# A change to a kernel

A Trainium2 kernel in raw Bass. Each change is traced through the code before it is run; then its result is given, and at the end why.

## The inputs

From the reference program:

~~~python
kernel_name = 'mk_recurrent_d2_jaxref_r8_cbd5b3'
~~~

The reference program's inputs, by name, type and shape:

~~~text
L0_attn_hidden_states: float32 [2, 1024, 128]
L0_attn_Wq: float32 [128, 128]
L0_attn_bq: float32 [128]
L0_attn_Wk: float32 [128, 128]
L0_attn_bk: float32 [128]
L0_attn_Wv: float32 [128, 128]
L0_attn_bv: float32 [128]
L0_attn_Wo: float32 [128, 128]
L0_attn_bo: float32 [128]
L0_attn_rel_emb: float32 [257, 8]
L0_attn_M: float32 [16, 8, 8]
L0_attn_z: float32 [16, 8]
L0_attn_gate_alpha: float32 []
L0_ffn_gate_w: float32 [32, 128]
L0_ffn_gate_bias: float32 [32]
L0_ffn_w_gate: float32 [32, 64, 128]
L0_ffn_w_up: float32 [32, 64, 128]
L0_ffn_w_down: float32 [32, 128, 64]
L0_ffn_sh_gate: float32 [128, 128]
L0_ffn_sh_up: float32 [128, 128]
L0_ffn_sh_down: float32 [128, 128]
L1_attn_Wqkv: float32 [128, 384]
L1_attn_Wproj: float32 [128, 128]
L1_attn_lambda_q1: float32 [64]
L1_attn_lambda_k1: float32 [64]
L1_attn_lambda_q2: float32 [64]
L1_attn_lambda_k2: float32 [64]
L1_ffn_Wqkv: float32 [6, 128, 3072]
L1_ffn_q_scale: float32 [6, 64]
L1_ffn_k_scale: float32 [6, 64]
L1_ffn_Wo: float32 [6, 1024, 128]
L1_ffn_ln_g: float32 [6, 128]
L1_ffn_ln_b: float32 [6, 128]
L1_ffn_W1: float32 [6, 128, 682]
L1_ffn_b1: float32 [6, 682]
L1_ffn_W2: float32 [6, 341, 128]
L1_ffn_b2: float32 [6, 128]
~~~

## The kernel

This version passes the check below. Parts that the changes do not touch are left out, as marked.

~~~python
from contextlib import ExitStack
import concourse.bass as bass
from concourse import mybir
F32 = mybir.dt.float32
BF16 = mybir.dt.bfloat16
ALU = mybir.AluOpType
ACT = mybir.ActivationFunctionType
AX = mybir.AxisListType
P = 128
B, S, D = 2, 1024, 128
T = B * S
NT = T // P
CH = 512
NC = T // CH
ST = S // P
LN2 = 0.6931471805599453
LN_EPS = 1e-5
HD = 8
# ... lines 19 to 22 left out
QPART = (0, 0, 1, 1, 0, 2)
KPART = (0, 1, 0, 1, 2, 0)
# ... lines 25 to 27 left out
    def __init__(self, eng, sem, start=0, per=0, turn=None):
        self.eng, self.sem, self.n, self.per, self.turn, self.start = eng, sem, start, per, turn, start
# ... lines 30 to 50 left out
    def sb(self, name, shape, dt=F32):
        return self.ctx.enter_context(self.nc.sbuf_tensor(f"{self.name}_{name}", shape, dt))
    def ps(self, name, shape, dt=F32):
        return self.ctx.enter_context(self.nc.psum_tensor(f"{self.name}_{name}", shape, dt))
    def sem(self, name):
        self.sems.append(self.nc.alloc_semaphore(f"{self.name}_{name}"))
        return self.sems[-1]
    def block(self):
        return self.ctx.enter_context(self.nc.Block())
def stage_norm(nc, name, ident, xT, xnT, x_dram=None, ident_dram=None):
    with Stage(nc, name) as st:
# ... lines 62 to 65 left out
        ps = st.ps("turned", [P, 8, CH])
        loaded, tokens_turned, tokens_ready = st.sem("loaded"), st.sem("tokens_turned"), st.sem("tokens_ready")
        var_ready, std_ready, normed = st.sem("var_ready"), st.sem("std_ready"), st.sem("normed")
        turned, chain = st.sem("turned"), st.sem("chain")
# ... lines 70 to 76 left out
        def _(pe):
            if x_dram is not None:
                pe.wait_ge(loaded, 32)
            for n in range(NT):
                src = x[:, n, :] if x_dram is not None else xT[:, n * P:(n + 1) * P]
# ... lines 82 to 90 left out
        def _(act):
            for c in range(NC):
                act.wait_ge(tokens_turned, c + 1)
                if x_dram is not None:
                    dst = xT[:, c * CH:(c + 1) * CH]
                else:
                    dst = x[:, 4 * c:4 * c + 4, :].rearrange("p n d -> p (n d)")
# ... lines 98 to 121 left out
def split_parts(link, dve, src, hi, mid, lo, r1, r2):
    link(dve.tensor_copy(hi, src))
    link(dve.tensor_tensor(r1, src, hi, ALU.subtract))
    link(dve.tensor_copy(mid, r1))
    link(dve.tensor_tensor(r2, r1, mid, ALU.subtract))
    link(dve.tensor_copy(lo, r2))
def stage_project0(nc, d, xT, xnT, qT, vaug):
    with Stage(nc, "proj0") as st:
# ... lines 130 to 137 left out
        parts = st.sb("parts", [P, 4, 3, T], BF16)
        r1, r2 = st.sb("r1", [P, T]), st.sb("r2", [P, T])
        qpos, qneg = st.sb("qpos", [P, T]), st.sb("qneg", [P, T])
        bound = st.sb("bound", [H0, T], BF16)
        ones = st.sb("ones", [P, S], BF16)
        ps = st.ps("qkv", [P, 8, CH])
        loaded, mm_done, copied, chain = st.sem("loaded"), st.sem("mm_done"), st.sem("copied"), st.sem("chain")
        v_mm, split_done, stored = st.sem("v_mm"), st.sem("split_done"), st.sem("stored")
# ... lines 146 to 148 left out
        NLOAD = 9
        @block.sync
        def _(sp):
# ... lines 152 to 158 left out
            for v in range(3):
                sp.dma_start(d["kp"][v, 0:B * H0, KROWS, :], ones[0:B * H0, :]).then_inc(stored, 16)
                n += 1
            for v in range(3):
                for h in range(0, 4, 2):
                    sp.dma_start(d["kp"][v, B * H0 + h:B * H0 + h + 2, :, :].rearrange("h r s -> (h r) s"),
                                 ones[0:2 * (KROWS + 1), :]).then_inc(stored, 16)
                    n += 1
            for h in range(0, 8, 2):
                sp.dma_start(d["qp"][B * H0 + h:B * H0 + h + 2, :, :].rearrange("h r s -> (h r) s"),
                             ones[0:2 * (KROWS + 1), :]).then_inc(stored, 16)
                n += 1
            sp.wait_ge(rel_split, 1)
            for blk in range(NPACK):
                sp.dma_start(d["relp"][blk * HD:(blk + 1) * HD, :], relparts[:, KPART[blk], :]).then_inc(stored, 16)
# ... lines 174 to 176 left out
            for v in range(4):
                sp.wait_ge(split_done, v + 1)
                for blk in range(NPACK):
                    part = (QPART if v == 0 else KPART)[blk]
                    for b in range(B):
                        pack = d["qp"] if v == 0 else d["kp"][v - 1]
                        dst = pack[b * H0:(b + 1) * H0, blk * HD:(blk + 1) * HD, :]
                        sp.dma_start(dst, parts[:, v, part, b * S:(b + 1) * S]).then_inc(stored, 16)
# ... lines 185 to 193 left out
        def _(pe):
            pe.wait_ge(loaded, 16 * NLOAD)
            for c in range(NC):
                cols = xnT[:, c * CH:(c + 1) * CH]
                if c >= 2:
                    pe.wait_ge(copied, 2 * c - 2)
# ... lines 200 to 206 left out
            pe.wait_ge(copied, 2 * NC)
# ... lines 208 to 213 left out
        def _(act):
            for c in range(NC):
                act.wait_ge(mm_done, 2 * c + 1)
                act.activation(qT[:, c * CH:(c + 1) * CH], ps[:, 2 * (c % 2), :], ACT.Identity,
                               bias=bq[:, 0:1]).then_inc(copied, 1)
                act.wait_ge(mm_done, 2 * c + 2)
                act.activation(kT[:, 0, c * CH:(c + 1) * CH], ps[:, 2 * (c % 2) + 1, :], ACT.Identity,
                               bias=bk[:, 0:1]).then_inc(copied, 1)
# ... lines 222 to 225 left out
        def _(dve):
            link = Chain(dve, chain)
            dve.memset(ones[:], 1.0).then_inc(ones_ready, 1)
            dve.memset(vaug[:], 1.0).then_inc(v_copied, 1)
            dve.wait_ge(loaded, 16 * NLOAD)
# ... lines 231 to 236 left out
            dve.wait_ge(copied, 2 * NC)
# ... lines 238 to 241 left out
            for v in range(4):
# ... lines 243 to 245 left out
                src = qT[:] if v == 0 else kT[:, v - 1, :]
# ... lines 247 to 293 left out
def stage_attention0(nc, d, vaug, ident):
    with Stage(nc, "attn0") as st:
# ... lines 296 to 312 left out
        stored = [st.sem("stored0"), st.sem("stored1")]
# ... lines 314 to 317 left out
        qk_done, rel_added, exp_done = st.sem("qk_done"), st.sem("rel_added"), st.sem("exp_done")
# ... lines 319 to 325 left out
        def _(sp):
# ... lines 327 to 331 left out
            def load_km(bh, slot):
                for r in first_row:
                    sp.dma_start(km[r:r + KROWS + 1, slot, :], d["kp"][0, bh, :, :]).then_inc(km_loaded[slot], 16)
# ... lines 335 to 346 left out
            def store(n, slot):
                sp.wait_ge(out_copied, n + 2)
                for quad in range(4):
                    e, c = quad // 2, quad % 2
                    sp.dma_start(d["o0"][2 * n + e, :, c * CH:(c + 1) * CH],
                                 ob[32 * quad:32 * quad + HD + 1, slot, :]).then_inc(stored[slot], 16)
# ... lines 353 to 355 left out
            def next_ka(g, p):
                sp.wait_ge(qk_done, GP * UNITS0 * g + UNITS0 * (p + 1) + 1)
# ... lines 358 to 371 left out
            with sp.Fori(0, NG // 2) as it:
                for s in range(2):
                    g = 2 * it + s
                    sp.wait_ge(qk_done, GP * UNITS0 * g + 1)
# ... lines 376 to 402 left out
        def _(pool):
            def copy_values(n, slot):
                pool.tensor_copy(vh[:, slot, :, :, 0:HD + 1], vaug[:, bass.ds(2 * n, 2), :, :]).then_inc(v_copied, 1)
# ... lines 406 to 415 left out
        def _(pe):
# ... lines 417 to 445 left out
            def turn_rows(g, p):
# ... lines 447 to 449 left out
                pe.transpose(ps[0:2 * ST, MAXB + pos % MAXRING, 0:P], mcol[:, p % 2, 0, :], ident[:]).then_inc(rows_turned, 1)
# ... lines 451 to 473 left out
            def scores(g, s, p, a):
# ... lines 475 to 490 left out
                mm.then_inc(qk_done, 1)
# ... lines 492 to 503 left out
            pe.sem_inc(qk_done, 1)
# ... lines 505 to 534 left out
        def _(act):
# ... lines 536 to 543 left out
            with act.Fori(0, NG // 2) as it:
                for s in range(2):
# ... lines 546 to 561 left out
                    for p in range(GP):
                        for a in range(UNITS0):
# ... lines 564 to 567 left out
                            else:
                                act.wait_ge(qk_done, GP * UNITS0 * g + unit + 2)
# ... lines 570 to 580 left out
        def _(dve):
# ... lines 582 to 595 left out
            def add_rel(g, p, a):
# ... lines 597 to 604 left out
                dve.wait_ge(qk_done, GP * UNITS0 * g + unit + 2)
# ... lines 606 to 630 left out
def stage_combine0(nc, d, xT, sT):
    with Stage(nc, "comb0") as st:
# ... lines 633 to 647 left out
        def _(sp):
            sp.dma_start(qT[:], d["x_stash"][1]).then_inc(q_back, 16)
            for b in range(B):
                rows = d["o0"][b * H0:(b + 1) * H0, :, :]
                sp.dma_start(num[:, b * S:(b + 1) * S], rows[:, 0:HD, :]).then_inc(sums, 16)
                sp.dma_start(den[:, b * S:(b + 1) * S],
                             rows[:, HD:HD + 1, :].broadcast_to((H0, HD, S))).then_inc(sums, 16)
            for dst, src in ((wo, d["woT"]), (bo, d["bo"]), (mrep, d["mrep"]), (z, d["z"]), (blk, d["headblk"])):
                sp.dma_start(dst[:], src).then_inc(weights, 16)
# ... lines 657 to 708 left out
def stage_route(nc, d, xnT):
    with Stage(nc, "route") as st:
# ... lines 711 to 715 left out
        ident = st.sb("ident", [P, P])
# ... lines 717 to 719 left out
        loaded, logits, scored, weighted = st.sem("loaded"), st.sem("logits"), st.sem("scored"), st.sem("weighted")
        turned, copied, stored, chain = st.sem("turned"), st.sem("copied"), st.sem("stored"), st.sem("chain")
        block = st.block()
        @block.sync
        def _(sp):
            sp.dma_start(gw[:], d["gate_wT"]).then_inc(loaded, 16)
            sp.dma_start(gb[:], d["gate_bias"].partition_broadcast(P)).then_inc(loaded, 16)
            sp.dma_start(ident[:], d["ident"]).then_inc(loaded, 16)
            sp.wait_ge(copied, 4)
# ... lines 729 to 731 left out
        def _(pe):
            pe.wait_ge(loaded, 48)
# ... lines 734 to 737 left out
            for n in range(NT):
                mm = pe.transpose(psT[:, n // 4, (n % 4) * P:(n % 4 + 1) * P], pick[:, n, :], ident[:])
                if n % 4 == 3:
                    mm.then_inc(turned, 1)
        @block.scalar
        def _(act):
            act.wait_ge(logits, 1)
            act.activation(score[:].rearrange("p a b -> p (a b)"), ps[:], ACT.Sigmoid).then_inc(scored, 1)
            for c in range(4):
                act.wait_ge(turned, c + 1)
                act.copy(cT[:, c * CH:(c + 1) * CH], psT[:, c, :]).then_inc(copied, 1)
        @block.vector
        def _(dve):
            link = Chain(dve, chain)
            dve.wait_ge(scored, 1)
            dve.wait_ge(loaded, 48)
# ... lines 754 to 781 left out
def stage_experts(nc, d, xnT, sT, xT):
    NP = E_ // 2
    with Stage(nc, "moe") as st:
# ... lines 785 to 790 left out
        loaded = [st.sem("loaded0"), st.sem("loaded1")]
# ... lines 792 to 799 left out
        def _(sp):
            def load(src, slot):
                sp.dma_start(w[:, slot, :, :], src).then_inc(loaded[slot], 16)
            def load_weights(i, slot):
                for e in range(2):
                    row = d["combineT"][bass.ds(2 * i + e, 1), :]
                    sp.dma_start(cb[e * EI:(e + 1) * EI, slot, :],
                                 row.broadcast_to((EI, T))).then_inc(cb_loaded[slot], 16)
# ... lines 808 to 819 left out
        def _(pe):
# ... lines 821 to 830 left out
            pe.wait_ge(loaded[0], 16)
# ... lines 832 to 835 left out
            pe.wait_ge(loaded[1], 16)
            up(1, 0, 4)
            down(0, 3, 3, first=True)
            with pe.Fori(0, NP // 2 - 1) as i:
                for s in range(2):
# ... lines 841 to 845 left out
                    pe.wait_ge(loaded[1 - slot], 16 * (i + 2))
                    up(1 - slot, 0, k + 4)
                    down(slot, 3, k + 3)
            for s in range(2):
# ... lines 850 to 854 left out
                if s == 0:
                    pe.wait_ge(loaded[0], 16 * (NP // 2 + 1))
# ... lines 857 to 906 left out
NQ1, NK1 = 32, 8
QPK = NQ1 // NK1
QPART1 = (0, 0, 0, 1, 1, 2)
KPART1 = (0, 1, 2, 0, 1, 0)
LAMBDA_INIT = 0.8 - 0.6 * 2.718281828459045 ** (-0.3)
def stage_masks(nc, d, ident, identb, negmask):
    with Stage(nc, "masks") as st:
        m = st.sb("m", [P, 2, P])
        ones = st.sb("ones", [P, S], BF16)
        loaded, ready, stored = st.sem("loaded"), st.sem("ready"), st.sem("stored")
        block = st.block()
        @block.sync
        def _(sp):
# ... lines 920 to 942 stand in the diff
        pv = st.ps("pv", [P, 2, CH])
        loaded, mm_done, copied, chain = st.sem("loaded"), st.sem("mm_done"), st.sem("copied"), st.sem("chain")
        v_mm, split_done, stored, mm_used = st.sem("v_mm"), st.sem("split_done"), st.sem("stored"), st.sem("mm_used")
        v_ready, v_stored, v_loaded, ones_ready = (st.sem("v_ready"), st.sem("v_stored"), st.sem("v_loaded"),
# ... lines 947 to 966 stand in the diff
            sp.wait_ge(v_ready, 2)
            sp.dma_start(d["v1"].rearrange("(n p) c -> p n c", p=P), vtok[:]).then_inc(v_stored, 16)
            sp.wait_ge(v_stored, 16)
            sp.wait_ge(ones_ready, 1)
            for c in range(8):
# ... lines 972 to 984 stand in the diff
            for n in range(NT):
                mm = pe.matmul(pv[:, n // 8, (n % 8) * NV:(n % 8 + 1) * NV], xnT[:, n * P:(n + 1) * P],
                               w[:, 2 * D + NV:2 * D + 2 * NV], start=True, stop=True)
                if n % 8 == 7:
                    mm.then_inc(v_mm, 1)
            k = 0
            for j, (lo, hi) in enumerate(((0, D), (D, 2 * D), (2 * D, 2 * D + NV))):
                for c in range(NC):
                    if k >= 6:
                        pe.wait_ge(mm_used, k - 5)
                    pe.matmul(ps[0:hi - lo, k % 6, :], w[:, lo:hi], xnT[:, c * CH:(c + 1) * CH],
# ... lines 996 to 998 left out
        def _(act):
            for c in range(2):
                act.wait_ge(v_mm, c + 1)
                act.copy(vtok[:, 8 * c:8 * c + 8, :].rearrange("p a b -> p (a b)"), pv[:, c, :]).then_inc(v_ready, 1)
            k = 0
            for j, rows in enumerate((P, P, NV)):
                for c in range(NC):
# ... lines 1006 to 1026 stand in the diff
    blk = n = 0
    while blk < NPACK:
        end = blk + 1
        while end < NPACK and parts[end] == parts[end - 1] + 1:
            end += 1
        rows = dst[blk * HD:end * HD]
        eng.dma_start(rows, src[parts[blk]:parts[blk] + end - blk]).then_inc(signal, 16)
        blk, n = end, n + 1
    return n
# ... lines 1036 to 1041 stand in the diff
def place(u):
    return (u % 2) * (ST // 2) + u // 2
def later_tiles(J, c):
    return sum(1 for u in range(J, ST) if u % 2 == c)
def pair_units():
    units = [[(J, c, 0)] for J in range(4) for c in range(2)]
# ... lines 1048 to 1056 left out
PAIR_UNITS = pair_units()
UNITS = PAIRS * len(PAIR_UNITS)
# ... lines 1059 to 1061 left out
GROUPS = PAIRS * PIECES
def pieces_at(a):
    now = [PIECES * p + i for p in range(PAIRS) for i in range(PIECES) if 11 * p + PV_SLOT[i] == a]
    late = [PIECES + i for i in range(PIECES) if 11 + PV_SLOT[i] - UNITS == a]
    return late, now
LATE = sum(len(pieces_at(a)[0]) for a in range(UNITS))
# ... lines 1068 to 1071 left out
def max_steps():
    full = [("full", p, u) for u in range(4, ST) for p in range(PAIRS)]
    diag = [("diag", None, i) for i in range(4)]
    rest = [("ones", None, 0)] + [("twos", None, u) for u in (2, 6)] + [("threes", p, u) for u in (3, 7)
                                                                        for p in range(PAIRS)]
    steps = [full[0], full[1], ("turn", None, None)]
    for i in range(4):
        steps += [diag[i], full[2 + i]] + rest[i:i + 1]
    return steps + full[6:] + rest[4:]
MAX_STEPS = max_steps()
STEP_POS = [2 * i - (1 if i > T_STEP else 0) for i in range(len(MAX_STEPS) + 1)]
RING_LEN = STEP_POS[-1]
MAX_UNITS = RING_LEN - 1
# ... lines 1085 to 1095 stand in the diff
        mp = st.sb("mp", [P, 2, 3, QPK, ST])
        mcol = st.sb("mcol", [P, QPK, ST])
        mrow = st.sb("mrow", [QPK * ST, 2, P], BF16)
        pr = st.sb("pr", [P, PRU, 2, CH])
        vh = st.sb("vh", [P, 2, ST, VW])
        ob = st.sb("ob", [P, 2, CH])
        ps = st.ps("ps", [P, 8, CH])
        OUT, MAXB = 4, 5
        loaded = [st.sem(f"loaded{i}") for i in range(4)]
        stored = [st.sem("stored0"), st.sem("stored1")]
        ones_loaded, zeroed, turned, v_copied = (st.sem("ones_loaded"), st.sem("zeroed"), st.sem("turned"),
                                                   st.sem("v_copied"))
        scored, maxed, mcol_ready = st.sem("scored"), st.sem("maxed"), st.sem("mcol_ready")
        rows_turned, rows_ready, rows_loaded = st.sem("rows_turned"), st.sem("rows_ready"), st.sem("rows_loaded")
# ... lines 1110 to 1115 stand in the diff
        @block.sync
        def _(sp):
            def load(kv, slot):
# ... lines 1119 to 1126 stand in the diff
                    row = 64 * (h // 2) + KROWS
                    dst = qt[row:row + 1, slot, h % 2, :, :]
                    src = mrow[h * ST:(h + 1) * ST, k % 2, :]
                    sp.dma_start(dst, src).then_inc(rows_loaded, 16)
            def store(row, slot):
                for quad in range(4):
                    e, c = quad // 2, quad % 2
                    sp.dma_start(d["o1"][row + 2 * e, :, c * CH:(c + 1) * CH],
                                 ob[32 * quad:32 * quad + HD + 1, slot, :]).then_inc(stored[slot], 16)
            sp.wait_ge(zeroed, 1)
            for slot in range(2):
                for half in range(2):
                    row = 64 * half + KROWS
# ... lines 1140 to 1154 stand in the diff
                    load_rows(s + 1, (s + 1) % 4)
            sp.wait_ge(out_copied, 2 * NKH + 1)
            store(QPK * NKH + 1, 0)
            sp.wait_ge(stored[0], 16 + 64 * (NKH + 1))
# ... lines 1159 to 1175 stand in the diff
            pool.memset(kp[:], 0.0)
            pool.memset(pr[:], 0.0)
            pool.memset(vh[:], 0.0).then_inc(zeroed, 1)
            pool.wait_ge(zeroed, 1)
# ... lines 1180 to 1186 stand in the diff
                    kv = 4 * i + s
                    for a in range(UNITS):
                        if a == 7:
# ... lines 1190 to 1199 stand in the diff
                if first and pos < RING:
                    return
                if pos < RING:
                    pe.wait_ge(maxed, MAX_UNITS * (kv - 1) + unit_index(pos + RING_LEN - RING) + 1)
                elif pos - RING == STEP_POS[T_STEP]:
                    if not first:
# ... lines 1206 to 1208 left out
            def max_step(kv, slot, i, first=False):
                kind, p, u = MAX_STEPS[i]
                pos = STEP_POS[i]
                if kind == "turn":
# ... lines 1213 to 1216 left out
                    pe.transpose(ps[0:QPK * ST, MAXB + pos % RING, 0:P], mcol[:].rearrange("p h u -> p (h u)"),
                                 ident[:]).then_inc(rows_turned, 1)
                    return
                if i == 0:
                    pe.wait_ge(turned, 5 * kv + 5)
                if kind == "diag":
                    for half in range(2):
                        claim(kv, pos + half, first)
                        pe.matmul(ps[:, MAXB + (pos + half) % RING, :], identb[:],
                                  negmask[:, 1, :].unsqueeze(1).broadcast_to((P, 4, P)), start=True, stop=True)
                for half in range(2):
                    bank = ps[:, MAXB + (pos + half) % RING, :]
                    rows = halves[half]
                    if kind != "diag":
                        claim(kv, pos + half, first)
                    queries = lambda p, u: qt[rows, slot, p, place(u), :]
                    keys = lambda lo, hi: kh[rows, slot, lo * P:hi * P]
# ... lines 1234 to 1240 left out
                    elif kind == "ones":
# ... lines 1242 to 1252 left out
            def qk(kv, slot, a):
                p = a // 11
                pe.wait_ge(exp_done, kv * UNITS + a + 1 + UNITS)
# ... lines 1256 to 1258 left out
                for J, c, at in hidden_parts(a):
                    for e in range(2):
                        pe.matmul(ps[:, 2 * (a % 2) + e, at:at + P], identb[:], negmask[:, 0, :], start=first, stop=True,
                                  skip_group_check=True)
                    first = False
                for J, c, at in PAIR_UNITS[a % 11]:
                    tiles = later_tiles(J, c)
                    for e in range(2):
                        rows = halves[e]
# ... lines 1268 to 1270 left out
                mm.then_inc(qk_done, 1)
            def pv(kv, slot, g):
                last = 11 * (g // PIECES) + PV_UNITS[g % PIECES][-1]
                pe.wait_ge(exp_done, kv * UNITS + last + 3 + UNITS)
# ... lines 1275 to 1288 left out
            pe.sem_inc(qk_done, 1)
# ... lines 1290 to 1316 left out
        def _(act):
# ... lines 1318 to 1326 left out
            act.sem_inc(exp_done, UNITS + 2)
            act.wait_ge(zeroed, 1)
            negate_rows(0, 0, 0)
            with act.Fori(0, NKH // 4) as i:
                for s in range(4):
                    kv = 4 * i + s
                    for a in range(UNITS):
# ... lines 1334 to 1337 left out
                        act.wait_ge(qk_done, kv * UNITS + a + 2)
# ... lines 1339 to 1350 left out
        def _(dve):
            def reduce_step(kv, slot, i):
# ... lines 1353 to 1355 left out
                for half in range(2):
                    pos = STEP_POS[i] + half
                    bank = ps[:, MAXB + pos % RING, :]
                    heads = slice(2 * half, 2 * half + 2)
                    if kind == "diag":
                        src = bank.rearrange("p (h u k) -> p h u k", h=2, u=2)
                        dst = mp[:, slot, 0, heads, u:ST:4]
                    elif kind == "full":
                        src = bank
                        dst = mp[:, slot, 1, 2 * half + p, place(u):place(u) + 1]
                    elif kind == "ones":
                        src = bank.rearrange("p (h u k) -> p h u k", h=2, u=2)
                        dst = mp[:, slot, 2, heads, 4:7:2]
                    elif kind == "twos":
                        src = bank.rearrange("p (h k) -> p h k", h=2)
                        dst = mp[:, slot, 2, heads, place(u)]
                    else:
                        src = bank[:, 0:3 * P]
                        dst = mp[:, slot, 2, 2 * half + p, place(u):place(u) + 1]
                    dve.wait_ge(scored, MAX_UNITS * kv + unit_index(pos) + 1)
                    dve.tensor_reduce(dst, src, AX.X, ALU.max).then_inc(maxed, 1)
# ... lines 1377 to 1399 left out
def stage_combine1(nc, d, sT):
    with Stage(nc, "comb1") as st:
# ... lines 1402 to 1414 left out
        def _(sp):
# ... lines 1416 to 1418 left out
            for j in range(2):
                for b in range(B):
                    rows = d["o1"][OROW + b * NQ1:OROW + (b + 1) * NQ1].rearrange("(n j) r s -> j n r s", j=2)[j]
                    sp.dma_start(num[j][:, b * S:(b + 1) * S], rows[:, 0:HD, :]).then_inc(sums[j], 16)
                    sp.dma_start(den[j][:, b * S:(b + 1) * S],
                                 rows[:, HD:HD + 1, :].broadcast_to((NQ1 // 2, HD, S))).then_inc(sums[j], 16)
# ... lines 1425 to 1432 left out
        def _(pe):
            pe.wait_ge(weights, 16 * 5)
            pe.wait_ge(mixed, 4)
            for b in range(B):
                for t in range(ST):
                    rows = num[1][:, b * S + t * P:b * S + (t + 1) * P]
# ... lines 1439 to 1448 left out
        def _(dve):
# ... lines 1450 to 1463 left out
            for b in range(B):
                for o in range(2):
                    dst = num[1][:, b * S:(b + 1) * S].rearrange("p (m o t c) -> p o m c t", m=4, o=2, t=4)[:, o]
                    src = num[0][:, b * S + o * CH:b * S + (o + 1) * CH].rearrange("p (m c t) -> p m c t", m=4, t=4)
                    dve.tensor_scalar(dst, src, 1.0 - LAMBDA_INIT, None, ALU.mult).then_inc(mixed, 1)
# ... lines 1469 to 1474 left out
DH = 64
WIN = 32
GI = 341
GT = (P, P, GI - 2 * P)
# ... lines 1479 to 1490 left out
TURN_AT = {0: 1, 1: 2, 3: 3, 4: 4, 5: 5, 7: 6, 8: 7}
# ... lines 1492 to 1495 left out
def value_parts(t):
    parts = []
# ... lines 1498 to 1507 left out
def stage_transformer(nc, d, ident, identb, yT):
    with Stage(nc, "tr") as st:
# ... lines 1510 to 1519 left out
        ones = st.sb("ones", [P, DH])
# ... lines 1521 to 1545 left out
        S_ = st.sem
# ... lines 1547 to 1551 left out
        summed, nq_ready, turned, qk_ready = S_("summed"), S_("nq_ready"), S_("turned"), S_("qk_ready")
# ... lines 1553 to 1565 left out
        def at_least(eng, sem, value):
            if not (isinstance(value, int) and value <= 0):
                eng.wait_ge(sem, value)
# ... lines 1569 to 1577 left out
        def _(sp):
# ... lines 1579 to 1589 left out
            def load_ffn(L):
                sp.dma_start(w1[:], d["w1"][bass.ds(L, 1)].rearrange("o p a -> (o p) a")).then_inc(ffn_loaded, 16)
                sp.dma_start(w2[:], d["w2"][bass.ds(L, 1)].rearrange("o p a b -> (o p) a b")
                             ).then_inc(ffn_loaded, 16)
            def tile_values(n, t):
                sp.wait_ge(v_copied, NTT * n + t + 1)
                for q, src, dst, rows in value_parts(t):
                    sp.dma_start(v[dst:dst + rows, q, :], va[src:src + rows, t % 2, :]).then_inc(v_tiled[t % 2], 16)
# ... lines 1598 to 1623 left out
        def _(pe):
# ... lines 1625 to 1628 left out
            def scores(n, s):
# ... lines 1630 to 1640 left out
                for p in range(NPAIR):
                    for e in range(2):
                        rows = slice(e * DH, (e + 1) * DH)
# ... lines 1644 to 1685 left out
            def turn(n, t):
                g = NTT * n + t
                for i, x in ((0, 1), (1, 0)):
# ... lines 1689 to 1692 left out
                    mm.then_inc(turned, 1)
# ... lines 1694 to 1714 left out
            def up(k, c, L, rotated):
                pe.wait_ge(normed, k + 1)
                pe.wait_ge(ffn_loaded, 32 * L + 32)
                for t in range(3):
# ... lines 1719 to 1723 left out
                    rows, lo, bank = GT[t], t * P, (X0, PQ, X0)[t]
# ... lines 1725 to 1800 left out
        def _(act):
# ... lines 1802 to 1834 left out
            def copy_turned(n, t):
                g = NTT * n + t
                act.wait_ge(turned, 2 * g + 1)
                act.copy(qT[:, :, t * P:(t + 1) * P], ps[:, X1, :].rearrange("p (a c) -> p a c", c=P)
                         ).then_inc(qk_ready, 1)
                act.wait_ge(turned, 2 * g + 2)
# ... lines 1841 to 1850 left out
            def gelus(k):
                for t in range(3):
                    act.wait_ge(up_done, 3 * k + t + 1)
                    rows, bank = GT[t], (X1, PK, X1)[t]
                    act.activation(gl[0:rows, t, :], ps[0:rows, bank, :], ACT.Gelu,
                                   bias=col[0:rows, C_GATE + t:C_GATE + t + 1]).then_inc(gelu_done, 1)
# ... lines 1857 to 1912 left out
        def _(dve):
# ... lines 1914 to 1943 left out
            def shifted(dst, b, c, signal):
                lo = c * CH
                src = yT[:, b * S:(b + 1) * S]
                dve.tensor_copy(dst[0:DH, 0:CH], src[0:DH, lo:lo + CH])
                skip = 1 if c == 0 else 0
                dve.tensor_copy(dst[DH:P, skip:CH], src[DH:P, lo - 1 + skip:lo + CH - 1]).then_inc(signal, 1)
# ... lines 1950 to 1963 left out
            def gate(k):
                for t in range(3):
                    rows, bank = GT[t], (X0, PQ, X0)[t]
                    dve.wait_ge(gelu_done, 3 * k + t + 1)
                    dve.scalar_tensor_tensor(hid[0:rows, t, :], ps[0:rows, bank, :], col[0:rows, C_A + t:C_A + t + 1],
                                             gl[0:rows, t, :], ALU.add, ALU.mult).then_inc(h_ready, 1)
# ... lines 1970 to 2060 left out
        def _(pool):
            def combine(g, slot):
# ... lines 2063 to 2067 left out
                at_least(pool, turned, 2 * g - 2)
# ... lines 2069 to 2082 left out
def build(nc, d):
    with ExitStack() as ctx:
# ... lines 2085 to 2087 left out
        sb = lambda n, s, t=F32: ctx.enter_context(nc.sbuf_tensor(n, s, t))
        ident = sb("ident", [P, P])
        xnT = sb("xnT", [P, T])
        values, sv = scope()
        with values:
            vaug = sv("vaug", [P, B * H0, ST, HD + 1])
            inner, si = scope()
            with inner:
                xT, qT = si("xT", [P, T]), si("qT", [P, T])
                stage_norm(nc, "norm0", ident, xT, xnT, x_dram=d["x"], ident_dram=d["ident"])
                stage_project0(nc, d, xT, xnT, qT, vaug)
            stage_attention0(nc, d, vaug, ident)
        outer, so = scope()
        with outer:
            xT, sT = so("xT2", [P, T]), so("sT", [P, T])
            stage_combine0(nc, d, xT, sT)
            stage_route(nc, d, xnT)
            stage_experts(nc, d, xnT, sT, xT)
            stage_norm(nc, "norm1", ident, xT, xnT)
            inner, si = scope()
            with inner:
# ... lines 2109 to 2116 stand in the diff
        with inner:
            identb = si("identb2", [P, P], BF16)
            stage_ident(nc, ident, identb)
            stage_transformer(nc, d, ident, identb, xnT)
        stage_final(nc, d, ident, xnT)
def stage_ident(nc, ident, identb):
    with Stage(nc, "ident") as st:
        block = st.block()
        @block.vector
        def _(dve):
            dve.tensor_copy(identb[:], ident[:])
def stage_stash(nc, d, xT, sT):
    with Stage(nc, "stash") as st:
        stored = st.sem("stored")
# ... lines 2131 to 2136 left out
def stage_final(nc, d, ident, yT):
    with Stage(nc, "final") as st:
        xT, sT = st.sb("xT", [P, T]), st.sb("sT", [P, T])
        back = st.sem("back")
        g = st.sb("g", [P, T])
        x = st.sb("x", [P, NT, D])
        ps = st.ps("ps", [P, 4, CH])
        silu_done, chain, ready, turned, copied, stored = (st.sem("silu_done"), st.sem("chain"), st.sem("ready"),
                                                           st.sem("turned"), st.sem("copied"), st.sem("stored"))
        block = st.block()
        @block.scalar
        def _(act):
# ... lines 2149 to 2151 left out
            for c in range(NC):
                act.wait_ge(turned, c + 1)
                act.copy(x[:, 4 * c:4 * c + 4, :].rearrange("p a b -> p (a b)"), ps[:, c, :]).then_inc(copied, 1)
# ... lines 2155 to 2164 left out
        def _(pe):
            for n in range(NT):
                if n % 4 == 0:
                    pe.wait_ge(ready, n // 4 + 1)
                mm = pe.transpose(ps[:, n // 4, (n % 4) * P:(n % 4 + 1) * P], g[:, n * P:(n + 1) * P], ident[:])
                if n % 4 == 3:
                    mm.then_inc(turned, 1)
        @block.sync
        def _(sp):
# ... lines 2174 to 2176 left out
            for c in range(NC):
                sp.wait_ge(copied, c + 1)
                sp.dma_start(out[:, 4 * c:4 * c + 4, :], x[:, 4 * c:4 * c + 4, :]).then_inc(stored, 16)
            sp.wait_ge(stored, 16 * NC)
def host_arrays(inputs):
# ... lines 2182 to 2186 left out
    for n in "qkvo":
        a[f"w{n}T"] = c(g[f"L0_attn_W{n}"].T)
# ... lines 2189 to 2192 left out
    a["rel_rows"] = c(np.tile(rel.T, (H0, 1)))
    reversed_index = np.clip(255 - np.arange(CH), -128, 128) + 128
    a["rel_reversed"] = c(rel[reversed_index].T)
    a["mrep"] = c(np.tile(g["L0_attn_M"].reshape(P, HD), (1, H0)))
    a["z"] = g["L0_attn_z"].reshape(P, 1)
    a["alpha"] = g["L0_attn_gate_alpha"].reshape(1)
    a["headblk"] = np.kron(np.eye(H0, dtype=np.float32), np.ones((HD, HD), np.float32))
    a["gate_wT"] = c(g["L0_ffn_gate_w"].T)
    a["gate_bias"] = g["L0_ffn_gate_bias"].reshape(E_)
    moe = np.zeros((E_ // 2 + 1, P, 3, P), np.float32)
    moe[0, :, 0], moe[0, :, 1], moe[0, :, 2] = g["L0_ffn_sh_gate"].T, g["L0_ffn_sh_up"].T, g["L0_ffn_sh_down"].T
# ... lines 2204 to 2208 left out
    a["lam"] = np.stack([g[f"L1_attn_lambda_{n}"] for n in ("q1", "k1", "q2", "k2")])
# ... lines 2210 to 2212 left out
    a["negmask"] = np.stack([hidden, hidden.T], axis=1)
    half = np.arange(0, DH, 2, dtype=np.float32)
# ... lines 2215 to 2241 left out
        col[:, :n, C_A + t] = g["L1_ffn_b1"][:, t * P:t * P + n]
        col[:, :n, C_GATE + t] = g["L1_ffn_b1"][:, GI + t * P:GI + t * P + n]
    a["col"] = col
    a["ident"] = np.eye(P, dtype=np.float32)
    a["headsel"] = np.repeat(np.eye(H0, dtype=np.float32), HD, axis=0)
    return a
# ... lines 2248 to 2255 stand in the diff
    "qp": ([B * H0 + GH, KROWS + 1, S], BF16),
    "o0": ([B * H0, HD + 1, S], F32),
    "kp": ([3, B * H0 + 4, KROWS + 1, S], BF16),
    "relp": ([KROWS, CH], BF16),
    "x_stash": ([2, P, T], F32),
}
def kernel(**inputs):
# ... lines 2263 to 2272 left out
    d["out"] = nc.dram_tensor("out", (T, D), F32, kind="ExternalOutput").ap()
    build(nc, d)
    r = run(nc, [{f"in_{n}": a for n, a in arrays.items()}], core_ids=[0])
    return r.results[0]["out"].reshape(B, S, D)
~~~

## The check

Each version is built for the chip and then run in the instruction-level simulator with its race detector on. The run must end, and the outputs must be finite and agree with the reference within bounds. A version can fail by a data race, a semaphore race, a deadlock, NaN or inf, wrong values, a read of memory that it has not written, or a refusal by the build. The simulator fills memory that was never written with NaN and refuses most reads of bytes that still belong to an earlier tile.

## Change 1, to the kernel above

~~~diff
--- before.py
+++ after.py
@@ -920,23 +920,29 @@
             sp.dma_start(m[:], d["negmask"]).then_inc(loaded, 16)
             sp.wait_ge(ready, 1)
             sp.dma_start(d["ones1"], ones[0:1, :]).then_inc(stored, 16)
-            for h in range(2):
-                sp.dma_start(d["k1"][:, :, B * NK1 + h, :].rearrange("v e s -> (v e) s"), ones[0:3 * HD, :]
-                             ).then_inc(stored, 16)
-            for h in range(2 * QPK):
-                sp.dma_start(d["q1"][:, :, B * NQ1 + h, :].rearrange("v e s -> (v e) s"), ones[0:3 * HD, :]
-                             ).then_inc(stored, 16)
-            sp.wait_ge(stored, 16 * (3 + 2 * QPK))
+            sp.wait_ge(stored, 16)
         @block.vector
         def _(dve):
             dve.memset(ones[:], 1.0).then_inc(ready, 1)
             dve.tensor_copy(identb[:], ident[:])
             dve.wait_ge(loaded, 16)
             dve.tensor_copy(negmask[:], m[:])
-def stage_project1(nc, d, xnT, vaug):
+AHEAD = 4
+FIRST = 2
+MOVES = 9
+def move_q(eng, d, parts, kv, ct, signal):
+    for part in range(3):
+        dst = d["q1"][part, :, bass.ds(kv, 1), ct * 16 * P:(ct + 1) * 16 * P]
+        eng.dma_start(dst.rearrange("e o (c t) -> c e (o t)", t=P), parts[:, ct, part, bass.ds(kv * P, P)]
+                      ).then_inc(signal, 16)
+def move_k(eng, d, parts, kv, signal):
+    for part in range(3):
+        dst = d["k1"][part, :, bass.ds(kv, 1), :]
+        eng.dma_start(dst.rearrange("e o (c t) -> c e (o t)", t=P), parts[0:NK1 * HD, 2, part, bass.ds(kv * P, P)]
+                      ).then_inc(signal, 16)
+def stage_project1(nc, d, xnT, vaug, parts):
     with Stage(nc, "proj1") as st:
         w = st.sb("w", [P, 2 * D + 2 * NK1 * HD])
-        parts = st.sb("parts", [P, 3, 3, T], BF16)
         r0, r1, r2 = st.sb("r0", [P, 3, T]), st.sb("r1", [P, T]), st.sb("r2", [P, T])
         vtok = st.sb("vtok", [P, NT, NK1 * HD])
         ps = st.ps("ps", [P, 6, CH])
@@ -947,20 +953,6 @@
                                                    st.sem("ones_ready"))
         block = st.block()
         NV = NK1 * HD
-        def store_q(eng, ct, groups, signal):
-            for part in range(3):
-                for c in groups:
-                    dst = d["q1"][part, :, 0:B * NQ1, (16 * ct + c) * 32:(16 * ct + c + 1) * 32]
-                    eng.dma_start(dst, parts[c * HD:(c + 1) * HD, ct, part, :].rearrange("p (h t) -> p h t", t=32)
-                                  ).then_inc(signal, 16)
-            return 3 * len(groups)
-        def store_k(eng, groups, signal):
-            for part in range(3):
-                for c in groups:
-                    dst = d["k1"][part, :, 0:B * NK1, :].rearrange("e h (j c t) -> c e (h j) t", c=8, t=16)[c]
-                    eng.dma_start(dst, parts[c * HD:(c + 1) * HD, 2, part, :].rearrange("p (j t) -> p j t", t=16)
-                                  ).then_inc(signal, 16)
-            return 3 * len(groups)
         @block.sync
         def _(sp):
             sp.dma_start(w[:], d["wqkv1"]).then_inc(loaded, 16)
@@ -972,13 +964,12 @@
                 sp.dma_start(vaug[c:P:8, 0:B * NK1 * ST, 0:HD],
                              d["v1"][:, c * HD:(c + 1) * HD].rearrange("(j t) e -> t j e", t=16)).then_inc(v_loaded, 16)
             sp.wait_ge(v_loaded, 16 * 8)
-            n = 0
             for ct in range(2):
                 sp.wait_ge(split_done, ct + 1)
-                n += store_q(sp, ct, range(0, 8), stored)
+                move_q(sp, d, parts, 0, ct, stored)
             sp.wait_ge(split_done, 3)
-            n += store_k(sp, range(0, 4), stored)
-            sp.wait_ge(stored, 16 * n)
+            move_k(sp, d, parts, 0, stored)
+            sp.wait_ge(stored, 16 * MOVES)
         @block.tensor
         def _(pe):
             pe.wait_ge(loaded, 16)
@@ -1006,21 +997,21 @@
                     act.wait_ge(mm_done, k + 1)
                     act.copy(r0[0:rows, j, c * CH:(c + 1) * CH], ps[0:rows, k % 6, :]).then_inc(mm_used, 1)
                     k += 1
-            n = 0
             for ct in range(2):
                 act.wait_ge(split_done, ct + 1)
-                n += store_q(act, ct, range(8, 16), copied)
+                move_q(act, d, parts, 1, ct, copied)
             act.wait_ge(split_done, 3)
-            n += store_k(act, range(4, 8), copied)
-            act.wait_ge(copied, 16 * n)
+            move_k(act, d, parts, 1, copied)
+            act.wait_ge(copied, 16 * MOVES)
         @block.vector
         def _(dve):
             link = Chain(dve, chain)
             dve.memset(vaug[:], 1.0).then_inc(ones_ready, 1)
+            dve.memset(parts[:, :, :, T:], 0.0)
             for j, rows in enumerate((P, P, NV)):
                 dve.wait_ge(mm_used, NC * (j + 1))
-                split_parts(link, dve, r0[0:rows, j, :], parts[0:rows, j, 0, :], parts[0:rows, j, 1, :],
-                            parts[0:rows, j, 2, :], r1[0:rows, :], r2[0:rows, :])
+                split_parts(link, dve, r0[0:rows, j, :], parts[0:rows, j, 0, 0:T], parts[0:rows, j, 1, 0:T],
+                            parts[0:rows, j, 2, 0:T], r1[0:rows, :], r2[0:rows, :])
                 dve.sem_inc(split_done, 1)
 NLOADS = 3 + 4
 def load_packed(eng, dst, src, parts, signal):
@@ -1036,6 +1027,7 @@
 RING = 3
 T_STEP = 2
 LEAD_STEPS = 8
+TURN_AT = 8
 PAIRS = 2
 PRU = 8
 OROW = QPK
@@ -1085,11 +1077,11 @@
 assert RING_LEN % RING == 0 and len(MAX_STEPS) == 20 and MAX_STEPS[T_STEP][0] == "turn"
 def unit_index(pos):
     return pos if pos < STEP_POS[T_STEP] else pos - 1
-def stage_attention1(nc, d, vaug, ident, identb, negmask):
+def stage_attention1(nc, d, vaug, parts, ident, identb, negmask):
     NKH = B * NK1
     NB = KROWS + 1
     with Stage(nc, "attn1") as st:
-        qh = st.sb("qh", [P, 2, PAIRS, S], BF16)
+        qh = st.sb("qh", [P, 2, 32, PAIRS * 32], BF16)
         kp = st.sb("kp", [P, 2, S], BF16)
         kh = st.sb("kh", [P, 4, S], BF16)
         qt = st.sb("qt", [P, 4, PAIRS, ST, P], BF16)
@@ -1110,6 +1102,7 @@
         qk_done, exp_done = st.sem("qk_done"), st.sem("exp_done")
         pv_done, out_copied, begun = st.sem("pv_done"), st.sem("out_copied"), st.sem("begun")
         pool_begun = st.sem("pool_begun")
+        moved = [st.sem("moved0"), st.sem("moved1")]
         block = st.block()
         halves = (slice(0, 64), slice(64, 128))
         NLOAD = 2 * NLOADS
@@ -1119,8 +1112,9 @@
                 n = 0
                 for half in range(2):
                     n += load_packed(sp, kp[halves[half], slot % 2, :], d["k1"][:, :, kv, :], KPART1, loaded[slot])
-                    heads = bass.ds(kv * QPK + 2 * half, PAIRS)
-                    n += load_packed(sp, qh[halves[half], slot % 2], d["q1"][:, :, heads, :], QPART1, loaded[slot])
+                    heads = d["q1"][:, :, bass.ds(kv, 1), :].rearrange("a e o (c x) -> a e (o c) x", x=P)
+                    n += load_packed(sp, qh[halves[half], slot % 2], heads[:, :, :, 64 * half:64 * half + 64], QPART1,
+                                     loaded[slot])
                 assert n == NLOAD, n
             def load_rows(k, slot):
                 for h in range(QPK):
@@ -1140,15 +1134,26 @@
                     sp.dma_start(kp[row:row + 1, slot, :], d["ones1"]).then_inc(ones_loaded, 16)
             load(0, 0)
             load(1, 1)
+            for kv in range(FIRST, AHEAD):
+                for ct in range(2):
+                    move_q(sp, d, parts, kv, ct, moved[kv % 2])
+                move_k(sp, d, parts, kv, moved[kv % 2])
+            sp.wait_ge(turned, 5)
+            sp.wait_ge(moved[0], 16 * MOVES)
+            load(2, 2)
             sp.wait_ge(rows_ready, 1)
             load_rows(0, 0)
             with sp.Fori(0, NKH // 4) as i:
                 for s in range(4):
                     kv = 4 * i + s
-                    sp.wait_ge(qk_done, kv * UNITS + 1)
-                    load(kv + 2, (s + 2) % 4)
                     sp.wait_ge(out_copied, 2 * kv + 1)
                     store(QPK * kv + 1, 0)
+                    sp.wait_ge(turned, 5 * kv + 10)
+                    sp.wait_ge(moved[(s + 1) % 2], 16 * MOVES * (2 * i + (s + 3) // 2))
+                    load(kv + 3, (s + 3) % 4)
+                    for ct in range(2):
+                        move_q(sp, d, parts, kv + AHEAD, ct, moved[s % 2])
+                    move_k(sp, d, parts, kv + AHEAD, moved[s % 2])
                     sp.wait_ge(out_copied, 2 * kv + 2)
                     store(QPK * kv + OROW, 1)
                     sp.wait_ge(rows_ready, kv + 2)
@@ -1159,17 +1164,23 @@
             sp.wait_ge(stored[1], 16 + 64 * NKH)
             sp.wait_ge(rows_loaded, 16 + 64 * (NKH + 1))
             for slot in range(4):
-                sp.wait_ge(loaded[slot], 16 * NLOAD * (NKH // 4 + (1 if slot < 2 else 0)))
+                sp.wait_ge(loaded[slot], 16 * NLOAD * (NKH // 4 + (1 if slot < 3 else 0)))
+            for x in range(2):
+                sp.wait_ge(moved[x], 16 * MOVES * (NKH + AHEAD - FIRST) // 2)
         @block.gpsimd
         def _(pool):
-            def turn_heads(slot):
+            def turn_keys(slot):
                 pool.tensor_copy(kh[:, slot, :].rearrange("p (j t c) -> p j t c", t=16, c=8),
-                                 kp[:, slot % 2, :].rearrange("p (j c t) -> p j t c", c=8, t=16)).then_inc(turned, 1)
-                for p in range(PAIRS):
-                    for c in range(2):
-                        src = qh[:, slot % 2, p, :].rearrange("p (c m o t) -> p o m c t", c=32, o=2, t=4)
-                        pool.tensor_copy(qt[:, slot, p, c * 4:c * 4 + 4, :].rearrange("p m (c t) -> p m c t", t=4),
-                                         src[:, c]).then_inc(turned, 1)
+                                 kp[:, slot % 2, :].rearrange("p (c j t) -> p j t c", c=8, t=16)).then_inc(turned, 1)
+            def turn_queries(slot, p, c):
+                src = qh[:, slot % 2, :, :].rearrange("p c (h m o t) -> p h o m c t", h=2, o=2, t=4)
+                pool.tensor_copy(qt[:, slot, p, c * 4:c * 4 + 4, :].rearrange("p m (c t) -> p m c t", t=4),
+                                 src[:, p, c]).then_inc(turned, 1)
+            def turn_piece(slot, i):
+                if i == 0:
+                    turn_keys(slot)
+                else:
+                    turn_queries(slot, (i - 1) // 2, (i - 1) % 2)
             def copy_values(kv, slot):
                 pool.tensor_copy(vh[:, slot, :, 0:HD + 1], vaug[:, bass.ds(kv * ST, ST), :]).then_inc(v_copied, 1)
             pool.memset(qh[:], 0.0)
@@ -1180,7 +1191,8 @@
             pool.wait_ge(ones_loaded, 16 * 4)
             for slot in range(2):
                 pool.wait_ge(loaded[slot], 16 * NLOAD)
-                turn_heads(slot)
+                for x in range(5):
+                    turn_piece(slot, x)
             copy_values(0, 0)
             with pool.Fori(0, NKH // 4) as i:
                 for s in range(4):
@@ -1190,10 +1202,11 @@
                             pool.wait_ge(pv_done, GROUPS * kv + GROUPS)
                             pool.sem_inc(pool_begun, 1)
                             copy_values(kv + 1, (s + 1) % 2)
-                        if a == 10:
+                        if a == TURN_AT:
                             pool.wait_ge(loaded[(s + 2) % 4], 16 * NLOAD * (i + 1 + (1 if s >= 2 else 0)))
                             pool.sem_inc(pool_begun, 1)
-                            turn_heads((s + 2) % 4)
+                            for x in range(5):
+                                turn_piece((s + 2) % 4, x)
         @block.tensor
         def _(pe):
             def claim(kv, pos, first):
@@ -2109,8 +2122,9 @@
                 vaug1 = si("vaug1", [P, (B * NK1 + 1) * ST, HD + 1])
                 identb, negmask = si("identb", [P, P], BF16), si("negmask", [P, 2, P], BF16)
                 stage_masks(nc, d, ident, identb, negmask)
-                stage_project1(nc, d, xnT, vaug1)
-                stage_attention1(nc, d, vaug1, ident, identb, negmask)
+                parts1 = si("parts1", [P, 3, 3, T + AHEAD * P], BF16)
+                stage_project1(nc, d, xnT, vaug1, parts1)
+                stage_attention1(nc, d, vaug1, parts1, ident, identb, negmask)
             stage_combine1(nc, d, sT)
             stage_stash(nc, d, xT, sT)
         inner, si = scope()
@@ -2248,8 +2262,8 @@
 SCRATCH = {
     "xs_stash": ([2, P, T], F32),
     "v1": ([T, NK1 * HD], F32),
-    "q1": ([3, HD, (B * NK1 + 2) * QPK, S], BF16),
-    "k1": ([3, HD, B * NK1 + 2, S], BF16),
+    "q1": ([3, HD, B * NK1 + AHEAD, QPK * S], BF16),
+    "k1": ([3, HD, B * NK1 + AHEAD, S], BF16),
     "ones1": ([1, S], BF16),
     "o1": ([B * NQ1 + OROW, HD + 1, S], F32),
     "combineT": ([E_, T], F32),
~~~

### Trace

1. The diff, hunk by hunk.
   - stage_masks: drops the ones fill of the `k1`/`q1` pad heads. The final wait becomes `stored >= 16`.
   - Constants AHEAD=4, FIRST=2, MOVES=9. New `move_q` and `move_k` write DRAM `q1`/`k1` from SBUF `parts`. `parts` is now a parameter.
   - proj1: `store_q`/`store_k` are gone. SP moves head group 0 on `stored`, Activation moves group 1 on `copied`. The vector engine zeroes `parts[:, :, :, T:]` and splits into `0:T`.
   - TURN_AT=8 replaces 10.
   - attn1: `qh` becomes [P,2,32,64]. Two `moved` semaphores are added. `load` slices `q1` anew. The SP loop loads kv+3 and moves kv+4. Final counts change.
   - Pool: turn functions are rewritten for the new layouts.
   - build: `parts1` is [P,3,3,2560] BF16. SCRATCH: `q1` is [3,8,20,4096] and `k1` is [3,8,20,1024].

2. Layout of q. The old code read column h*32+t of row c*8+e and put it at position (16ct+c)*32+t of head h. In the new `move_q`, group kv owns columns 128kv..128kv+127, which are heads 4kv..4kv+3 with t=32 each. The destination order (c,e,x) over 16×8×128 matches rows c*8+e, and the offset is ct*2048 + c*128 + h*32 + t. `load` views 4096 as (c=32, x=128) and takes `64 * half:64 * half + 64`, which is heads 2half and 2half+1. `qh` therefore holds [c][h][t]. `"p c (h m o t) -> p h o m c t"` with h=2, o=2, t=4 gives m=4, and `src[:, p, c]` is [128,4,32,4], equal to the target view. The old (c m o t) had the same t split, so the values agree.

3. Layout of k. Column h*128 + j*16 + t of row c*8+e went to j*128+c*16+t. It now goes to c*128 + j*16 + t, and `turn_keys` reads "(c j t) -> p j t c" with c=8, t=16. The destination (j t c) is unchanged. The j=2 source is `parts[0:NK1 * HD, 2, ...]`, 64 rows, all written by the split. Rows 64..127 of that plane are never read.

4. Are the DMA shapes legal? [128,128] against [16,8,128] is the same kind of pairing as `num[:, ...]` against `rows[:, 0:HD, :]`, where 128 partitions meet [16,8,1024] that cannot merge. In `load`, a and e merge because the step of a is 8 times that of e. So the source is (8n,32,64) and the destination is 8n rows of 2048 contiguous elements. QPART1 makes runs [0],[1],[2,3],[4,5], which is 4. KPART1 makes 3. The total of 14 satisfies `assert n == NLOAD`. Whether the builder likes register offsets on both sides of a DMA is not shown by the printed lines, and nothing printed forbids it.

5. Bounds and first writes. The last move is kv=15+4=19: columns 2432..2559 of 2560, DRAM index 19 of 20. The last load is 18. Moves cover 0 and 1 (proj1), 2 and 3 (prologue), and 4..19 (loop), so each loaded head is written. Heads 16..19 read the pad, which `dve.memset(parts[:, :, :, T:], 0.0)` zeroes inside proj1; the reads come in the next stage. `stage_ident` likewise hands over an unsignalled copy at its stage end. The old pad was ones and the new one is zeros: finite scores. The pad heads serve only the look-ahead.

6. proj1 counts. Two `move_q` of 3 plus `move_k` of 3 make 9. SP waits `stored` 144 and Activation waits `copied` 144. Each move follows `split_done` of its own plane. Both waits close before the stage ends, so loads 0 and 1 read landed data. DMAs on one queue are not ordered by the queue, as the Trainium skill says under "Two DMAs through the same engine are not ordered", so these semaphores are what matters.

7. `moved` in attn1. The prologue puts kv=2 on moved[0] and kv=3 on moved[1], 144 each. `load(2,2)` waits moved[0] >= 144. Iteration kv waits for kv+3 with factor 2i+(s+3)//2:
   - kv=0: moved[1] >= 144.
   - kv=1: moved[0] >= 288, met by moves 2 and 4.
   - kv=6 (i=1, s=2): moved[1] >= 144*4, moves 3,5,7,9.
   - kv=15 (i=3, s=3): moved[0] >= 144*9, moves 2..18.

   Could a later DMA's increments fill an earlier count? The warning in "Why a DMA increments its semaphore by 16 and not by 1" applies to sharing. Move kv+4 is issued on moved[s%2] only after kv+2 on that semaphore was waited for in full, in iteration kv-1 or the prologue. Each wait equals everything issued so far on that semaphore, so partial counts cannot satisfy it. The final total is 144*18//2=1296, nine moves per parity.

8. Reuse of `qh`/`kp` (two slots). `load(2,2)` overwrites slot 0 after `turned >= 5`, which is one keys copy and four query copies of head 0. Iteration kv overwrites slot (kv+1)%2 after `turned >= 5kv+10`, meaning heads 0..kv+1. Pool starts with 10 and adds 5 per iteration. At kv=0 the wait is 10; at 7 it is 45, supplied by pool iteration 6; at 15 it is 85, head 16, whose slot 0 is just what load 18 takes. This replaces the removed `qk_done` wait exactly where the hazard lies.

9. `loaded`. Pool iteration kv needs head kv+2: loads of its slot number i+1+(s>=2), as written. Loads 0..18 give five to slots 0, 1, 2 and four to slot 3, matching `slot < 3`. A load of the same semaphore four heads later follows a `turned` value that pool reaches only after its own wait.

10. Can earlier turning overwrite `qt`/`kh` still in use? Loads now arrive earlier, so the lost delay must not have been the guard. Slot (kv+2)%4 belonged to kv-2. In pool order the turn follows the a==7 `pv_done` wait, which must free `vh` slot (s+1)%2, last read by PV of kv-1. PE issues the scores of kv-2 before the final PV of kv-1, and MATMULs complete in order. That wait therefore covers the readers. TURN_AT 8 or 10 emits the same pool order, since only a==7 and this test emit anything.

11. Is there a cycle? SP at kv waits `out_copied` 2kv+1, then `turned` 5kv+10 from pool iteration kv-1. That pool iteration needs load kv+1, issued in SP iteration kv-2 (or earlier for small kv), and PV of kv-2. Load kv+2 for pool iteration kv comes from SP iteration kv-1, before its `load_rows(kv)`. All dependencies point backwards. In the prologue, `turned >= 5` needs `ones_loaded`, `zeroed` and load 0, all issued before. The row stores into `qt` remain behind `rows_ready`, which depends on the turned head.

12. Space. `parts1` is 46080 bytes. The printed attn1 tensors are near 75 KiB, with outer tensors near 30 KiB, well under 208 KiB. proj1 adds about 46 KiB of its own.

13. Forecast. No fault was found. The riskiest new access is the reload of a `qh`/`kp` slot one head earlier, closed by `sp.wait_ge(turned, 5 * kv + 10)`; the DRAM hand-off is closed by the exact `moved` wait. What remains is builder treatment of the two-sided dynamic DMA. The version should pass.

Verdict before the run: it passes the check (chance of passing: 84 in 100).

### Result

The version deadlocked.

~~~text
DeadlockException: Deadlock detected!
simulate(): machine quiescent with 6 timeline(s) still parked — deadlock:
  The program has branches, so an instruction said to be still to come may never run.
  Core 0: PE is stuck at I-10431 (RegisterAlu, just before kernel.py:1253): attn1_turned (Sem108) is 10 and must be >= 15. Everything found on this core that adds to it has run; PL I-9881 (TensorCopy, kernel.py:1177) is the last in program order.
  Core 0: DVE is stuck at I-12938 (TensorReduce, kernel.py:1389): attn1_scored (Sem110) is 76 and must be >= 77. PE I-10164 (Matmult, kernel.py:1261) adds 1 on each pass of its loop, and PE is stuck in that loop at I-10431; 151 more instructions would add to it.
  Core 0: PL is stuck at I-9912 (EventSemaphore, just before kernel.py:1185): attn1_pv_done (Sem118) is 19 and must be >= 28. PE I-10201 (Matmult, kernel.py:1298) adds 1 on each pass of its loop, and PE is stuck in that loop at I-10431; 58 more instructions would add to it.
  Core 0: ACT is stuck at I-12126 (RegisterAlu, just before kernel.py:1353): attn1_qk_done (Sem116) is 15 and must be >= 16. PE I-10157 (Matmult, kernel.py:1281) adds 1 on each pass of its loop, and PE is stuck in that loop at I-10431; 87 more instructions would add to it.
  Core 0: SP is stuck at I-23600 (FusedRegOps, just before kernel.py:1128): attn1_out_copied (Sem119) is 1 and must be >= 2. ACT I-12064 (TensorCopy, kernel.py:1334) adds 1 on each pass of its loop, and ACT is stuck in that loop at I-12126; 8 more instructions would add to it.
~~~

## Trying a fix

PE waits for `turned` >= 15 (head 2) and has 10. The message says everything that adds to `turned` has run, the last being Pool's I-9881, so the Pool loop holds no turning copies. The change sets `TURN_AT = 8`, but the module later runs `TURN_AT = {0: 1, 1: 2, 3: 3, ...}` for the transformer stage. `build` runs after both, so `a == TURN_AT` compares an integer with a dict and is never true. The ten copies before the loop are all. Pool likely stands in head 1, needing `pv_done` 28, which PE cannot supply; DVE, Activation and SP wait behind PE. The new constant's name is the slip. A repair can give attention1 its own name in definition and test; renaming the transformer's dict would touch uses not printed.

~~~diff
--- before.py
+++ after.py
@@ -1028,5 +1028,5 @@
 T_STEP = 2
 LEAD_STEPS = 8
-TURN_AT = 8
+HEAD_TURN_UNIT = 8
 PAIRS = 2
 PRU = 8
@@ -1203,5 +1203,5 @@
                             pool.sem_inc(pool_begun, 1)
                             copy_values(kv + 1, (s + 1) % 2)
-                        if a == TURN_AT:
+                        if a == HEAD_TURN_UNIT:
                             pool.wait_ge(loaded[(s + 2) % 4], 16 * NLOAD * (i + 1 + (1 if s >= 2 else 0)))
                             pool.sem_inc(pool_begun, 1)
~~~

The test becomes true at unit 8, so each Pool iteration emits five turning copies and head 2 brings `turned` to 15. `load(2, 2)` is already issued for it. SP's later waits, 5kv+10, are then supplied one iteration back. No memory or count changes. The risk is that the loop's loads, moves and slot reuse have not run past the first head, so a race or count fault there could now show; the recounted semaphores show none. Chance of passing: 85 in 100.

The patched version passed the check.

The run confirms the name clash: with the constant renamed, the check passes, and no second fault shows. That Pool stands in head 1 was a guess resting on left-out lines. The patched version was not run on a chip. The patch cures the fault: the turning block is emitted at unit 8, and nothing of the change is given up. The literal 8 in the test would serve as well.

## Why change 1 failed

Python looks up a global when the function runs, and `kernel` calls `build` after the whole module has loaded, so the later assignment wins. An `==` comparison of an integer with a dict is false and raises no error. The rule comes from Python and the order of the printed code. Before the change, the literal in `if a == 10:` protected these lines.

A chip would hang too (not run): the missing increments are absent from the program itself, and the Trainium skill, under "Debugging Trainium Hangs", lists unsatisfiable semaphore waits as a cause.

The trace in hindsight. Step 10 fails at "TURN_AT 8 or 10 emits the same pool order, since only a==7 and this test emit anything." It assumed that the name still held 8 when the stage was built. Step 1 recorded the constant without asking whether the name was already taken. The printed kernel binds it again at module level, after `stage_attention1` and before `stage_transformer`; a search for the name would have found the clash.

Other steps rest on the same assumption. Step 8 says "Pool starts with 10 and adds 5 per iteration", but in the failing version it adds 0. Step 9's Pool wait on `loaded` "as written", the one inside the loop, is never emitted. Step 11 takes `turned` 5kv+10 "from pool iteration kv-1", but for kv of 1 and more no Pool iteration supplies it. It looks for a cycle, yet a deadlock needs none where the producer is missing. The recounts in steps 2, 3 and 7 and the load totals in step 9 hold on the printed lines, and the patched version passed with them unchanged.

To carry over. When a change replaces a literal with a new module-level name, search the whole file for another assignment to that name, because a function called after loading sees the last one. Then confirm that the guarded block is really emitted before counting its semaphore increments.
